# A change to a kernel

A Trainium2 kernel in raw Bass. Each change is traced through the code before it is run; then its result is given, and at the end why.

## The inputs

From the reference program:

~~~python
kernel_name = 'mk_xattn_seq_d2_seqx_r4_1b2e32'
~~~

The reference program's inputs, by name, type and shape:

~~~text
x: float32 [16, 128, 512]
ctx_2048: float32 [16, 128, 512]
mask_BxS2_ik0: int32 [16, 128]
mask_Bx1xSxS2_ff0: float32 [16, 1, 128, 128]
L0_xattn_q_w: float32 [512, 512]
L0_xattn_q_b: float32 [512]
L0_xattn_kv_w: float32 [512, 1024]
L0_xattn_kv_b: float32 [1024]
L0_xattn_out_w: float32 [512, 512]
L0_xattn_out_b: float32 [512]
L0_xattn_postnorm_w: float32 [512]
L0_xattn_mlp_w1: float32 [512, 2048]
L0_xattn_mlp_b1: float32 [2048]
L0_xattn_mlp_w2: float32 [2048, 512]
L0_xattn_mlp_b2: float32 [512]
L1_xattn_Wq: float32 [512, 512]
L1_xattn_bq: float32 [512]
L1_xattn_Wk: float32 [512, 128]
L1_xattn_bk: float32 [128]
L1_xattn_Wv: float32 [512, 128]
L1_xattn_bv: float32 [128]
L1_xattn_Wo: float32 [512, 512]
L1_xattn_bo: float32 [512]
L1_xattn_gamma: float32 [512]
L1_xattn_beta: float32 [512]
~~~

## The kernel

This version passes the check below. Parts that the changes do not touch are left out, as marked.

~~~python
from contextlib import ExitStack
import concourse.bass as bass
from concourse import mybir
F32 = mybir.dt.float32
F32R = mybir.dt.float32r
I32 = mybir.dt.int32
ALU = mybir.AluOpType
ACT = mybir.ActivationFunctionType
AX = mybir.AxisListType
B, R, H = 16, 128, 512
P = 128
KC = H // P
# ... lines 13 to 18 left out
NEWTON = 3
# ... lines 20 to 26 left out
class Walk:
    def __init__(self, per_step):
        self.per_step, self.n, self.it, self.steps = per_step, dict.fromkeys(per_step, 0), None, 0
    def enter(self, it, steps):
        self.it, self.steps, self.entered = it, steps, dict(self.n)
    def leave(self, iterations):
# ... lines 33 to 36 left out
        self.it = None
    def so_far(self, name, slots=1, slot=0):
        before = (self.n[name] - slot + slots - 1) // slots
        if self.it is not None:
            assert self.per_step[name] * self.steps % slots == 0
            before = before + self.it * (self.per_step[name] * self.steps // slots)
# ... lines 43 to 45 left out
        before = self.so_far(name, slots, slot)
# ... lines 47 to 52 left out
class Staging:
# ... lines 54 to 74 left out
    def load(self, sp, u):
        before = self.sharing(u)[:-1]
        if before:
            sp.wait_ge(self.split, self.splits(before[-1] + 1))
        for parts, cols, frm in self.units[u][1]:
            to = self.view(u)[parts]
            sp.dma_start(to if cols is None else to[:, :, cols], frm).then_inc(self.loaded[self.slot(u)], 16)
# ... lines 82 to 87 left out
    def take_lo(self, nc, dve, u, targets):
        for n, (view, (hi, lo)) in enumerate(targets):
            dve.wait_ge(self.hi, self.splits(u) + n + 1)
            nc.vector.tensor_tensor(lo, view(self.view(u)), hi.bitcast(F32), ALU.subtract)\
# ... lines 92 to 94 left out
def split_product(nc, out, stationary, moving, chunks, first=True, last=True):
    for k in range(chunks):
        for a, b in PASSES:
            mm = nc.tensor.matmul(out, stationary(a, k), moving(b, k),
                                  start=first and k == 0 and (a, b) == PASSES[0],
                                  stop=last and k == chunks - 1 and (a, b) == PASSES[-1])
    return mm
def xattn_kernel(nc, x, ctx_rows, key_mask, add_mask, q_w0, q_b0, kv_w0, kv_b0, out_w0, out_b0, post_w0,
                 w1, b1, w2, b2, Wq, bq, Wk, bk, Wv, bv, Wo, bo, gamma, beta, out):
    with ExitStack() as top:
        ident = top.enter_context(nc.sbuf_tensor("ident", [P, P], F32))
        kept_n = nc.dram_tensor("kept_n", [B, P, KC, R], F32, kind="Internal").ap()
        kept_y = nc.dram_tensor("kept_y", [B, R, H], F32, kind="Internal").ap()
        kept_c = nc.dram_tensor("kept_c", [B, 2, P, KC, R], F32, kind="Internal").ap()
# ... lines 109 to 116 left out
        J = [top.enter_context(nc.psum_tensor(f"J{j}", [P, 512], F32)) for j in range(2)]
# ... lines 118 to 139 left out
        ahead = [top.enter_context(nc.sbuf_tensor(f"{name}_1", [P, width], F32))
                 for name, width in (("bq_all", H), ("bo_all", H), ("nw_all", H), ("nb_all", H),
# ... lines 142 to 152 left out
        def load_ahead(sp):
# ... lines 154 to 158 left out
            for s in range(2):
                sp.dma_start(ahead[5 + s][:, :], add_mask[s, 0]).then_inc(loaded[f"mask_loaded{s}"], 16)
                sp.wait_ge(sems["c_stored"][s], 32 * (B // 2))
# ... lines 162 to 171 left out
def attention(nc, top, staging, L, ident, handed, banks, x, ctx_rows, mask, q_b, kv_b, o_b,
              norm_w, norm_b, out):
    S, J, O, T = banks
# ... lines 175 to 178 left out
    def sem(name):
        return top.enter_context(nc.semaphore(f"{name}_{L}"))
# ... lines 181 to 185 left out
    with st:
# ... lines 187 to 195 left out
        nw_all = sb("nw_all", [P, H])
# ... lines 197 to 201 left out
        else:
            nb_all = sb("nb_all", [P, H])
# ... lines 204 to 212 left out
        if L == 0:
            KT = [[sb(f"KT{i}{h}", [P, KC, keys], F32R) for h in HALVES] for i in range(2)]
            V = [sb(f"V{i}", [P, 2, H]) for i in range(2)]
# ... lines 216 to 218 left out
        else:
            Cn = sb("Cn", [P, KW1])
            KT = [[sb(f"KT{i}{h}", [P, 2, R], F32R) for h in HALVES] for i in range(2)]
            V = [sb(f"V{i}", [P, SB, 2, 32]) for i in range(2)]
# ... lines 223 to 229 left out
        res = sb("res", [P, H])
        nrm = sb("nrm", [P, H])
        stat = sb("stat", [P, 16])
        if L == 1:
            three_halves = sb("three_halves", [P, 1])
            fin = [sb(f"fin{i}", [P, H]) for i in range(2)]
        consts_loaded, zeroed, prepared = map(sem, ("consts_loaded", "zeroed", "prepared"))
        if L == 0:
            staging.views = [t[:, 2 * u:2 * u + 2, :].rearrange("p j n -> p (j n)")
                             for t in pr + [pT] for u in range(2)]
            rows_loaded = [sem(f"rows_loaded{i}") for i in range(2)]
        else:
            rows_loaded = sems["y_loaded"]
            c_loaded = [sem(f"c_loaded{i}") for i in range(2)]
            parity_ready, c_hi = sem("parity_ready"), sem("c_hi")
        mask_loaded = [sem(f"mask_loaded{i}") for i in range(2)]
        stored = [sem(f"stored{i}") for i in range(2)]
        J_full = [sem(f"J_full{i}") for i in range(2)]
        J_taken = [sem(f"J_taken{i}") for i in range(2)]
        S_full = [sem(f"S_full{i}") for i in range(SB)]
        S_taken = [sem(f"S_taken{i}") for i in range(SB)]
        O_full, O_taken, T_full, T_taken = map(sem, ("O_full", "O_taken", "T_full", "T_taken"))
        (resid_ready, madd_ready, hT_hi, bank_seen, p_ready, rec_ready, normed,
         aT_hi, q_hi, k_hi, summed, squared, small, guess_ready, newton, root_ready, nrm_ready, scaled, fin_ready) = map(
            sem, ("resid_ready", "madd_ready", "hT_hi", "bank_seen", "p_ready", "rec_ready", "normed",
                  "aT_hi", "q_hi", "k_hi", "summed", "squared", "small", "guess_ready", "newton",
                  "root_ready", "nrm_ready", "scaled", "fin_ready"))
        PER_STEP = dict(J=10 if L == 0 else 5, S=2 * ROUNDS, O=ROUNDS, T=2 - L, entry=1, hT=len(KINDS),
                        pair=2 * ROUNDS, bank=SB * ROUNDS, q=1, k=KC, aT=ROUNDS, done=1, normed=1,
                        newton=4 * NEWTON, c=1, cin=1, cT=1,
                        small=1 + 1 + 2 * NEWTON if L == 0 else 3 + 1)
# ... lines 261 to 433 left out
        def all_entries(eng, w, do):
# ... lines 435 to 439 left out
            with eng.Fori(0, (B - 4) // 2) as it:
                w.enter(it, 2)
                entry(do, it * 2 + 2, 0)
                entry(do, it * 2 + 3, 1)
                w.leave((B - 4) // 2)
            do["handover"]()
            entry(do, B - 2, 0, turned=False)
            entry(do, B - 1, 1, ahead=False, turned=False)
            if L == 1:
                do["norm"](B - 2, 0)
                do["affine"](B - 2, 0)
            do["probs"](B - 1, 1, 1)
            do["values"](B - 1, 1, 1)
            do["output"](B - 1, 1)
            if L == 1:
                do["moments"](B - 1, 1)
                do["root"](B - 1, 1)
            do["norm"](B - 1, 1)
            do["affine"](B - 1, 1)
            do["finish"](B - 1, 1)
            do["store"](B - 1, 1)
        with nc.Block() as block:
            @block.sync
            def _(sp):
# ... lines 464 to 522 left out
                if L == 0:
# ... lines 524 to 528 left out
                    vectors([(bq_all[:, :], q_b), (bo_all[:, :], o_b), (nw_all[:, :], norm_w),
# ... lines 530 to 539 left out
                else:
                    for s in range(2):
                        sp.wait_ge(sems["y_stored"][s], 16 * (B // 2))
                        sp.wait_ge(sems["c_stored"][s], 32 * (B // 2))
                        sp.nop().then_inc(stored[s], 16)
                    load_context(0, 0)
                    load_mask(0, 0)
                    vectors([(bq_all[:, :], q_b), (bo_all[:, :], o_b), (nw_all[:, :], norm_w), (nb_all[:, :], norm_b),
# ... lines 548 to 553 left out
                    def store_out(b, s):
                        sp.wait_ge(fin_ready, b + 1)
                        sp.dma_start(out[b], fin[s][:, :]).then_inc(stored[s], 16)
                    load(0, 0)
                    load(1, 1)
                    with sp.Fori(0, (B - 4) // 2) as it:
                        for s in range(2):
                            load(it * 2 + s + 2, s)
                            store_out(it * 2 + s, s)
                    for b in range(B - 4, B):
                        store_out(b, b % 2)
                    for s in range(2):
                        sp.wait_ge(stored[s], 16 * (B // 2 + 1))
            @block.gpsimd
            def _(pool):
# ... lines 569 to 583 left out
                if L == 1:
                    pool.nop().then_inc(scaled, 1)
                def normalise(b, s, r, pair):
                    slot = r % 2
                    pool.wait_ge(rec_ready, w.event("pair"))
                    for j in (2 * pair, 2 * pair + 1):
                        part = pr[slot][:, j, :].rearrange("p (h k) -> p h k", k=keys)
                        by = rec[slot][:, j * per_bank:(j + 1) * per_bank]
                        pool.tensor_tensor(part, part, by.unsqueeze(2).broadcast_to([P, per_bank, keys]),
                                           ALU.mult).then_inc(normed, 1)
                def residual(b, s):
# ... lines 595 to 598 left out
                    pool.tensor_tensor(resid[s][:, :], natural_rows[s][1], bo_all[:, :], ALU.add)\
                        .then_inc(resid_ready, 1)
                def root(b, s):
                    y, t, h = (stat[:, c:c + 1] for c in (2, 3, 10))
                    pool.wait_ge(guess_ready, b + 1)
                    for _ in range(NEWTON):
                        for to, in0, in1, op in ((t, y, y, ALU.mult), (t, t, h, ALU.mult),
                                                 (t, t, three_halves[:, :], ALU.add), (y, y, t, ALU.mult)):
# ... lines 607 to 609 left out
                def affine(b, s):
                    if L == 1:
                        _, n = w.use("done", 2)
                        pool.wait_ge(nrm_ready, b + 1)
                        pool.wait_ge(stored[s], (n + 1) * 16)
                        pool.tensor_tensor(fin[s][:, :], nrm[:, :], nw_all[:, :], ALU.mult).then_inc(scaled, 1)
                        pool.wait_ge(scaled, b + 2)
                        pool.tensor_tensor(fin[s][:, :], fin[s][:, :], nb_all[:, :], ALU.add)\
                            .then_inc(fin_ready, 1)
                all_entries(pool, w, engine_ops(normalise=normalise, residual=residual, root=root, affine=affine))
            @block.scalar
            def _(act):
# ... lines 622 to 653 left out
                def turn_context(b, s):
# ... lines 655 to 658 left out
                    for a in range(2):
                        last = nc.scalar.activation(KT[s][0][:, a, :], J[j][:, 0:R], ACT.Copy,
                                                    scale=parity[:, a:a + 1])
                    last.then_inc(c_hi, 1)
# ... lines 663 to 665 left out
                def exp(b, s, r, j):
# ... lines 667 to 670 left out
                    for h in range(per_bank):
                        part = pr[slot][:, j, h * keys:(h + 1) * keys]
                        at = slice(j * per_bank + h, j * per_bank + h + 1)
                        last = nc.scalar.activation(part, part, ACT.Exp, bias=nmax[slot][:, at], scale=-1.0,
                                                    accum_out=den[slot][:, at])
                    last.then_inc(p_ready, 1)
# ... lines 677 to 681 left out
                def output(b, s):
                    j, n = w.use("J", 2)
                    if L == 0:
                        act.wait_ge(J_taken[j], n + 1)
                        nc.scalar.activation(nrm[:, :], res[:, :], ACT.Square, accum_out=stat[:, 0:1])\
# ... lines 687 to 700 left out
            def _(dve):
                w = Walk(PER_STEP)
                if L == 1:
                    halves = ident[:, :].rearrange("p (m a d) -> p a m d", a=2, d=DH1)
                    for a in range(2):
                        last = nc.vector.tensor_reduce(parity[:, a:a + 1], halves[:, a], AX.XY, ALU.add)
                        last.then_inc(parity_ready, 1)
# ... lines 708 to 713 left out
                def turn_low(b, s, kind):
                    if L == 0 and kind == 0:
                        _, n = w.use("entry", 2)
                        dve.wait_ge(mask_loaded[s], (n + 1) * 16)
                        nc.vector.tensor_scalar(madd[s][:, 0:R], mrow[s][:, :], 0.0, NEG, ALU.is_equal,
                                                ALU.mult).then_inc(madd_ready, 1)
# ... lines 720 to 722 left out
                    nc.vector.tensor_tensor(hT[1][:, :, of_kind[kind], :],
                                            J[j][:, :].rearrange("p (k r) -> p k r", k=KC),
                                            hT[0][:, :, of_kind[kind], :].bitcast(F32), ALU.subtract)\
                        .then_inc(J_taken[j], 1)
                def query(b, s):
# ... lines 728 to 732 left out
                    if L == 0:
                        nc.vector.tensor_tensor(Qn[:, :], J[j][:, :], bq_all[:, :], ALU.add)\
                            .then_inc(J_taken[j], 1)
                    else:
                        def by_group(t):
                            return t[:, :].rearrange("p (g c d) -> p g c d", c=GROUPS1, d=DH1)
                        nc.vector.tensor_tensor(Qn[:, :].rearrange("p (c g d) -> p g c d", c=GROUPS1, d=DH1),
                                                by_group(J[j]), by_group(bq_all), ALU.add)\
                            .then_inc(J_taken[j], 1)
                def key(b, s, c):
# ... lines 743 to 745 left out
                    nc.vector.scalar_tensor_tensor(KT[s][1][:, c, :], J[j][:, 0:keys], bk_part[:, c, 0:1],
                                                   KT[s][0][:, c, :].bitcast(F32), ALU.add, ALU.subtract)\
                        .then_inc(J_taken[j], 1)
                def context(b, s):
                    j, n = w.use("J", 2)
                    dve.wait_ge(J_full[j], n + 1)
                    nc.vector.tensor_tensor(Cn[:, :], J[j][:, 0:KW1], bc_all[:, 0:KW1], ALU.add)
                    for a in range(2):
                        def heads(t):
                            return t[:, KW1:2 * KW1].rearrange("p (m a d) -> p a m d", a=2, d=DH1)[:, a]
                        last = nc.vector.tensor_tensor(V[s][:, :, a, a * DH1:(a + 1) * DH1],
                                                       heads(J[j]), heads(bc_all), ALU.add)
                    last.then_inc(J_taken[j], 1)
                def value(b, s, kind):
                    j, n = w.use("J", 2)
                    dve.wait_ge(J_full[j], n + 1)
                    nc.vector.tensor_tensor(V[s][:, kind, :], J[j][:, :],
                                            bkv_all[:, :].rearrange("p (f two) -> p f two", two=2)[:, :, 1],
                                            ALU.add).then_inc(J_taken[j], 1)
                def turn_query(b, s):
# ... lines 766 to 768 left out
                    nc.vector.scalar_tensor_tensor(QT[s][1][:, :, :], T[:, :].rearrange("p (k r) -> p k r", k=KC),
                                                   scale, QT[s][0][:, :, :].bitcast(F32), ALU.mult, ALU.subtract)\
                        .then_inc(T_taken, 1)
                def turn_context(b, s):
# ... lines 773 to 775 left out
                    for a in range(2):
                        last = nc.vector.scalar_tensor_tensor(
                            KT[s][1][:, a, :], J[j][:, 0:R], parity[:, a:a + 1],
                            KT[s][0][:, a, :].bitcast(F32), ALU.mult, ALU.subtract)
                    last.then_inc(J_taken[j], 1)
# ... lines 781 to 783 left out
                def mask(b, s, r, pair):
# ... lines 785 to 792 left out
                    for j in (2 * pair, 2 * pair + 1):
                        dve.wait_ge(S_full[j], n + 1)
                        dve.nop().then_inc(bank_seen, 1)
                        for h in range(per_bank):
                            cols = slice(h * keys, (h + 1) * keys)
                            last = nc.vector.tensor_tensor_reduce(
                                pr[slot][:, j, cols], S[j][:, cols], madd[s][:, :], -1.0, FAR, ALU.add,
                                ALU.min, nmax[slot][:, j * per_bank + h:j * per_bank + h + 1])
                        last.then_inc(S_taken[j], 1)
                def normalise(b, s, r, pair):
                    slot = r % 2
                    sums = slice(pair * 2 * per_bank, (pair + 1) * 2 * per_bank)
                    for j in range(2):
                        last = w.event("bank")
                    dve.wait_ge(p_ready, last)
# ... lines 808 to 813 left out
                def values(b, s, r):
# ... lines 815 to 820 left out
                    nc.vector.tensor_tensor(lo, result, hi.bitcast(F32), ALU.subtract).then_inc(O_taken, 1)
                added = []
                def output(b, s):
# ... lines 824 to 827 left out
                    nc.vector.tensor_tensor(res[:, :], J[j][:, :], resid[s][:, :], ALU.add)\
                        .then_inc(J_taken[j], 1)
                def guess():
                    m, y, t, h = (stat[:, c:c + 1] for c in (1, 2, 3, 10))
                    nc.vector.tensor_scalar(h, m, -0.5, None, ALU.mult)
# ... lines 833 to 835 left out
                    nc.vector.tensor_scalar(y.bitcast(I32), t.bitcast(I32), -1.0, float(0x5F3759DF), ALU.mult,
                                            ALU.add).then_inc(guess_ready, 1)
                def newton_steps():
                    y, t, h = (stat[:, c:c + 1] for c in (2, 3, 10))
                    for _ in range(NEWTON):
                        nc.vector.scalar_tensor_tensor(t, y, h, y, ALU.mult, ALU.mult).then_inc(small, 1)
                        dve.wait_ge(small, w.event("small"))
                        nc.vector.scalar_tensor_tensor(y, t, 1.5, y, ALU.add, ALU.mult).then_inc(small, 1)
                        dve.wait_ge(small, w.event("small"))
                def moments(b, s):
                    if L == 1:
                        dve.wait_ge(*added[0])
                        nc.vector.bn_stats(stat[:, 4:10], res[:, :]).then_inc(summed, 1)
                        dve.wait_ge(summed, b + 1)
                        mean_e, var_e, mean_o, var_o, gap, var = (
                            stat[:, c:c + 1] for c in (5, 6, 8, 9, 11, 12))
                        nc.vector.tensor_tensor(stat[:, 0:1], mean_e, mean_o, ALU.add)
                        nc.vector.scalar_tensor_tensor(var, var_e, H * EPS, var_o, ALU.add, ALU.add)
                        nc.vector.tensor_tensor(gap, mean_e, mean_o, ALU.subtract).then_inc(small, 1)
                        dve.wait_ge(small, w.event("small"))
                        nc.vector.tensor_scalar(stat[:, 0:1], stat[:, 0:1], 0.5, None, ALU.mult)
                        nc.vector.scalar_tensor_tensor(stat[:, 13:14], gap, 0.25, gap, ALU.mult, ALU.mult)\
                            .then_inc(small, 1)
                        dve.wait_ge(small, w.event("small"))
                        nc.vector.scalar_tensor_tensor(stat[:, 1:2], var, 1.0 / H, stat[:, 13:14], ALU.mult,
                                                       ALU.add).then_inc(small, 1)
                        dve.wait_ge(small, w.event("small"))
                        guess()
                def norm(b, s):
                    done = w.event("normed")
                    if L == 0:
                        dve.wait_ge(squared, done)
                        nc.vector.tensor_scalar(stat[:, 1:2], stat[:, 0:1], 1.0 / H, EPS, ALU.mult, ALU.add)\
# ... lines 869 to 871 left out
                        dve.wait_ge(guess_ready, done)
                        newton_steps()
                        nc.vector.scalar_tensor_tensor(nrm[:, :], res[:, :], stat[:, 2:3], nw_all[:, :],
                                                       ALU.mult, ALU.mult).then_inc(nrm_ready, 1)
                    else:
                        dve.wait_ge(root_ready, done)
                        dve.wait_ge(scaled, done)
                        nc.vector.tensor_scalar(nrm[:, :], res[:, :], stat[:, 0:1], stat[:, 2:3],
                                                ALU.subtract, ALU.mult).then_inc(nrm_ready, 1)
# ... lines 881 to 889 left out
            def _(pe):
# ... lines 891 to 979 left out
                    pe.wait_ge(O_taken, n)
                    for j in range(SB):
                        pe.wait_ge(S_taken[j], turned[r] + 1)
                    if L == 0:
                        for c in range(RC):
                            for kind in range(2):
                                for j in range(SB):
                                    head = 4 * (RC * r + c) + j
                                    at = (c * 2 + kind) * R
                                    mm = nc.tensor.matmul(O[32 * j:32 * (j + 1), c * R:(c + 1) * R],
                                                          V[s][:, kind, head * DH0:(head + 1) * DH0],
                                                          pT[:, j, at:at + R], start=kind == 0, stop=kind == 1)
                    else:
                        for a in range(2):
                            for j in range(SB):
                                mm = nc.tensor.matmul(O[32 * j:32 * (j + 1), 0:RC * R], V[s][:, j, a, :],
                                                      pT[:, j, a * RC * R:(a + 1) * RC * R],
                                                      start=a == 0, stop=a == 1)
                    mm.then_inc(O_full, 1)
                def output(b, s):
                    pe.wait_ge(O_taken, w.event("done") * ROUNDS)
                    j, n = w.use("J", 2)
                    pe.wait_ge(J_taken[j], n)
                    split_product(nc, J[j][:, :], lambda h, k: aT[s if L else 0][h][:, k, :], lambda h, k: wo[h][:, k, :], KC)\
                        .then_inc(J_full[j], 1)
                def finish(b, s):
                    if L == 0:
                        _, n = w.use("T")
                        pe.wait_ge(T_taken, n)
                        pe.wait_ge(nrm_ready, w.so_far("done"))
                        for k in range(KC):
                            mm = nc.tensor.transpose(T[:, k * R:(k + 1) * R], nrm[:, k * P:(k + 1) * P], ident[:, :])
                        mm.then_inc(T_full, 1)
                all_entries(pe, w, engine_ops(weights_ready=weights_ready, turn=turn, query=query, key=key, value=value,
                                              turn_query=turn_query, context=context, turn_context=turn_context,
                                              scores=scores, probs=probs, values=values, output=output,
                                              finish=finish, projected=projected))
class Entry:
    def __init__(self, n, it=None):
# ... lines 1019 to 1024 stand in the diff
        fixed = self.n * per + more
        return fixed if self.it is None else self.it * (2 * per) + fixed
    def uses(self, per):
        fixed = (self.n // 2 + 1) * per
        return fixed if self.it is None else self.it * per + fixed
    def index(self):
        return self.n if self.it is None else self.it * 2 + self.n
def wait(eng, sem, value):
    if not isinstance(value, int) or value > 0:
        eng.wait_ge(sem, value)
def at(b, ahead, operation, *which):
    e = b.plus(ahead)
    if e.exists():
        operation(e, *which)
def all_periods(eng, period):
    for n in range(-2, 4):
        period(Entry(n))
    with eng.Fori(0, (B - 6) // 2) as it:
        period(Entry(4, it))
        period(Entry(5, it))
    for n in range(B - 2, B + 2):
        period(Entry(n))
def second_attention(nc, top, staging, ident, handed, banks, mask, weights, ahead, cT0, loaded, out):
    S, G, O, T = banks
    PT = (O, T)
    (_, kept_y, kept_c), _, y_rows, sems = handed
    STEPS, EIGHT = ROUNDS * SB, 2 * SB
    scale = float(DH1) ** -0.5
    KW1 = KV1 * DH1
    st = ExitStack()
    def sb(name, shape, dt=F32):
        return st.enter_context(nc.sbuf_tensor(f"{name}_1", shape, dt))
    def sem(name):
        return top.enter_context(nc.semaphore(f"{name}_1"))
    with st:
        wq, wo, wc = weights
        bq_all, bo_all, nw_all, nb_all, bc_all = ahead[:5]
        madd = ahead[5:]
        parity = sb("parity", [P, 2])
        three_halves = sb("three_halves", [P, 1])
        cT = [cT0, [sb(f"cT1{h}", [P, KC, R], F32R) for h in HALVES]]
        resid = [sb(f"resid{i}", [P, H]) for i in range(2)]
        hT = [sb(f"hT{h}", [P, KC, R], F32R) for h in HALVES]
        Qn = sb("Qn", [P, H])
        QT = [[sb(f"QT{i}{h}", [P, KC, R], F32R) for h in HALVES] for i in range(2)]
        Cn = sb("Cn", [P, KW1])
        KT = [[sb(f"KT{i}{h}", [P, 2, R], F32R) for h in HALVES] for i in range(2)]
        V = [sb(f"V{i}", [P, SB, 2, 32]) for i in range(2)]
        pr = [sb(f"pr{k}", [P, 2 * RC, R]) for k in range(STEPS)]
        nmax = [sb(f"nmax{k}", [P, 2 * RC]) for k in range(STEPS)]
        den = [sb(f"den{r}", [P, RC * EIGHT]) for r in range(ROUNDS)]
        rec = [sb(f"rec{r}", [P, RC * EIGHT]) for r in range(ROUNDS)]
        wide = [sb(f"wide{r}", [P, RC * EIGHT, DH1]) for r in range(ROUNDS)]
        pT = [sb(f"pT{r}", [P, SB, RC, 2, R]) for r in range(ROUNDS)]
        an = [sb(f"an{r}", [P, RC * R]) for r in range(ROUNDS)]
        inv = [sb(f"inv{r}", [P, RC * R]) for r in range(ROUNDS)]
        aT = [[sb(f"aT{i}{h}", [P, KC, R], F32R) for h in HALVES] for i in range(2)]
        res, nrm = sb("res", [P, H]), sb("nrm", [P, H])
        stat = sb("stat", [P, 16])
        fin = [sb(f"fin{i}", [P, H]) for i in range(2)]
        y_loaded = sems["y_loaded"]
        consts_loaded = loaded["consts_loaded"]
        mask_loaded, c_loaded = ([loaded[f"{n}{i}"] for i in range(2)] for n in ("mask_loaded", "c_loaded"))
        prepared, parity_ready = map(sem, ("prepared", "parity_ready"))
        stored = [sem(f"stored{i}") for i in range(2)]
        turned, q_full, qt_full, c_full, ct_full, s_full, o_full, out_full = map(
            sem, ("turned", "q_full", "qt_full", "c_full", "ct_full", "s_full", "o_full", "out_full"))
# ... lines 1092 to 1098 stand in the diff
        summed, small, guess_ready, nrm_ready = map(sem, ("summed", "small", "guess_ready", "nrm_ready"))
        a_hi, a_ready, resid_ready, newton, root_ready, scaled, fin_ready = map(
            sem, ("a_hi", "a_ready", "resid_ready", "newton", "root_ready", "scaled", "fin_ready"))
        SMALL = 3
        HOME = dict(turn=1, query=1, turn_query=1, context=0, turn_context=0, inverse0=1, inverse1=0, values0=0,
                    values1=0, output=1)
        ORDER = (("inverse1", -1), ("turn_query", 1), ("values1", -1), ("turn", 2), ("context", 1), ("output", -1),
                 ("turn_context", 1), ("inverse0", 0), ("values0", 0), ("query", 2))
        EMPTIED = dict(turn=(h_ready, 1, 1), query=(q_added, 1, 1), turn_query=(q_ready, 1, 1), context=(c_ready, 1, 1),
                       turn_context=(k_ready, 1, 1), inverse0=(r_spread, 2, 1), inverse1=(r_spread, 2, 2),
                       values0=(a_scaled, 2, 1), values1=(a_scaled, 2, 2), output=(res_ready, 1, 1))
        def bank(use):
            return G[HOME[use]]
        with nc.Block() as block:
            @block.sync
            def _(sp):
                def load_context(e):
                    wait(sp, c_full, e.count(1, -1))
                    for h in range(2):
                        sp.dma_start(cT[e.s][h][:, :, :].bitcast(F32), kept_c[e.index(), h])\
                            .then_inc(c_loaded[e.s], 16)
                def load_mask(e):
                    wait(sp, masked, e.count(STEPS, -STEPS))
                    sp.dma_start(madd[e.s][:, :], mask[e.index(), 0]).then_inc(mask_loaded[e.s], 16)
                def load_rows(e):
                    sp.wait_ge(resid_ready, e.count(1, -1))
                    sp.wait_ge(turned, e.count(1, -1))
                    sp.dma_start(y_rows[e.s][:, :], kept_y[e.index()]).then_inc(y_loaded[e.s], 16)
                def store(e):
                    sp.wait_ge(fin_ready, e.count(1, 1))
                    sp.dma_start(out[e.index()], fin[e.s][:, :]).then_inc(stored[e.s], 16)
                def first_two(e):
                    return e.it is None and e.n < 2
                def period(b):
                    if not first_two(b.plus(2)):
                        at(b, 2, load_context)
                    if not first_two(b.plus(2)):
                        at(b, 2, load_rows)
                    if not first_two(b.plus(2)):
                        at(b, 2, load_mask)
                    at(b, -2, store)
                for s in range(2):
                    sp.wait_ge(sems["y_stored"][s], 16 * (B // 2))
                    sp.nop().then_inc(stored[s], 16)
                load_context(Entry(1))
                all_periods(sp, period)
                for s in range(2):
                    sp.wait_ge(stored[s], 16 * (B // 2 + 1))
            @block.gpsimd
            def _(pool):
                for s in range(2):
                    pool.memset(V[s][:, :, :, :], 0.0).then_inc(prepared, 1)
                pool.memset(three_halves[:, :], 1.5).then_inc(prepared, 1)
                pool.wait_ge(prepared, 3)
                pool.wait_ge(consts_loaded, 96)
                pool.nop().then_inc(scaled, 1)
                def residual(e):
                    wait(pool, res_ready, e.count(1, -1))
                    pool.wait_ge(y_loaded[e.s], e.uses(16))
                    pool.tensor_tensor(resid[e.s][:, :], y_rows[e.s][:, :], bo_all[:, :], ALU.add)\
                        .then_inc(resid_ready, 1)
                def attended(e, r):
                    if r == 0:
                        wait(pool, out_full, e.count(1, -1))
                    hi, lo = (t[:, RC * r:RC * (r + 1), :].rearrange("p c r -> p (c r)") for t in aT[e.s])
                    pool.wait_ge(a_scaled, e.count(ROUNDS, r + 1))
                    pool.nop().then_inc(a_seen, 1)
                    pool.tensor_copy(hi, an[r][:, :]).then_inc(a_hi, 1)
                    pool.wait_ge(a_hi, e.count(ROUNDS, r + 1))
                    pool.tensor_tensor(lo, an[r][:, :], hi.bitcast(F32), ALU.subtract).then_inc(a_ready, 1)
                def widen(e, r):
                    pool.wait_ge(rec_ready, e.count(ROUNDS, r + 1))
                    wait(pool, r_full, e.count(ROUNDS, r - 1))
                    pool.nop().then_inc(rec_seen, 1)
# ... lines 1173 to 1178 stand in the diff
                    for _ in range(NEWTON):
                        for to, in0, in1, op in ((t, y, y, ALU.mult), (t, t, h, ALU.mult),
                                                 (t, t, three_halves[:, :], ALU.add), (y, y, t, ALU.mult)):
                            step += 1
                            pool.tensor_tensor(to, in0, in1, op).then_inc(newton, 1)
# ... lines 1184 to 1189 stand in the diff
                    pool.wait_ge(scaled, e.count(1, 2))
                    pool.tensor_tensor(fin[e.s][:, :], fin[e.s][:, :], nb_all[:, :], ALU.add).then_inc(fin_ready, 1)
                def period(b):
                    at(b, -1, attended, 0)
                    at(b, -1, widen, 1)
                    at(b, -2, root)
                    at(b, -1, attended, 1)
                    at(b, -2, affine)
                    at(b, 0, widen, 0)
                    at(b, 1, residual)
                all_periods(pool, period)
            @block.scalar
            def _(act):
                def turn(e):
                    act.wait_ge(turned, e.count(1, 1))
                    nc.scalar.activation(hT[0][:, :, :], bank("turn")[:, :].rearrange("p (k r) -> p k r", k=KC), ACT.Copy)\
                        .then_inc(h_hi, 1)
                def turn_query(e):
                    act.wait_ge(qt_full, e.count(1, 1))
                    nc.scalar.activation(QT[e.s][0][:, :, :], bank("turn_query")[:, :].rearrange("p (k r) -> p k r", k=KC),
                                         ACT.Copy, scale=scale).then_inc(q_hi, 1)
                def turn_context(e):
                    act.wait_ge(ct_full, e.count(1, 1))
                    for a in range(2):
                        last = nc.scalar.activation(KT[e.s][0][:, a, :], bank("turn_context")[:, 0:R], ACT.Copy,
                                                    scale=parity[:, a:a + 1])
                    last.then_inc(k_hi, 1)
                def exp(e, k):
                    r, j = k // SB, k % SB
                    act.wait_ge(masked, e.count(STEPS, k + 1))
                    if j == 0:
                        wait(act, rec_ready, e.count(ROUNDS, r - 1))
                    for i in range(2 * RC):
                        at = (i // 2) * EIGHT + 2 * j + i % 2
                        last = nc.scalar.activation(pr[k][:, i, :], pr[k][:, i, :], ACT.Exp, bias=nmax[k][:, i:i + 1],
                                                    scale=-1.0, accum_out=den[r][:, at:at + 1])
                    last.then_inc(exped, 1)
                def copy(e, k):
                    r, j = k // SB, k % SB
                    act.wait_ge(p_full[k % 2], e.count(SB, k // 2 + 1))
# ... lines 1230 to 1256 left out
            def _(dve):
                halves = ident[:, :].rearrange("p (m a d) -> p a m d", a=2, d=DH1)
                for a in range(2):
                    nc.vector.tensor_reduce(parity[:, a:a + 1], halves[:, a], AX.XY, ALU.add).then_inc(parity_ready, 1)
                def turn(e):
                    dve.wait_ge(h_hi, e.count(1, 1))
                    nc.vector.tensor_tensor(hT[1][:, :, :], bank("turn")[:, :].rearrange("p (k r) -> p k r", k=KC),
                                            hT[0][:, :, :].bitcast(F32), ALU.subtract).then_inc(h_ready, 1)
                def query(e):
# ... lines 1266 to 1268 left out
                    nc.vector.tensor_tensor(Qn[:, :].rearrange("p (c g d) -> p g c d", c=GROUPS1, d=DH1),
                                            by_group(bank("query")), by_group(bq_all), ALU.add).then_inc(q_added, 1)
                def turn_query(e):
                    dve.wait_ge(q_hi, e.count(1, 1))
                    nc.vector.scalar_tensor_tensor(QT[e.s][1][:, :, :], bank("turn_query")[:, :].rearrange("p (k r) -> p k r", k=KC),
                                                   scale, QT[e.s][0][:, :, :].bitcast(F32), ALU.mult, ALU.subtract)\
                        .then_inc(q_ready, 1)
                def context(e):
# ... lines 1277 to 1279 left out
                    nc.vector.tensor_tensor(Cn[:, :], bank("context")[:, 0:KW1], bc_all[:, 0:KW1], ALU.add)
                    for a in range(2):
                        last = nc.vector.tensor_tensor(V[e.s][:, :, a, a * DH1:(a + 1) * DH1],
                                                       heads(bank("context"), a), heads(bc_all, a), ALU.add)
                    last.then_inc(c_ready, 1)
                def turn_context(e):
                    dve.wait_ge(k_hi, e.count(1, 1))
                    for a in range(2):
                        last = nc.vector.scalar_tensor_tensor(
                            KT[e.s][1][:, a, :], bank("turn_context")[:, 0:R], parity[:, a:a + 1],
                            KT[e.s][0][:, a, :].bitcast(F32), ALU.mult, ALU.subtract)
                    last.then_inc(k_ready, 1)
                def mask_max(e, k):
                    j = k % SB
                    if k == 0:
                        dve.wait_ge(mask_loaded[e.s], e.uses(16))
# ... lines 1296 to 1298 left out
                    dve.nop().then_inc(scores_seen, 1)
                    for i in range(2 * RC):
                        last = nc.vector.tensor_tensor_reduce(
                            pr[k][:, i, :], S[j][:, i * R:(i + 1) * R], madd[e.s][:, :], -1.0, FAR, ALU.add, ALU.min,
                            nmax[k][:, i:i + 1])
                    last.then_inc(masked, 1)
                def invert(e, r):
                    dve.wait_ge(exped, e.count(STEPS, SB * r + SB))
                    wait(dve, rec_wide, e.count(ROUNDS, r - 1))
                    nc.vector.reciprocal(rec[r][:, :], den[r][:, :]).then_inc(rec_ready, 1)
                def copy(e, k):
                    r, j = k // SB, k % SB
                    dve.wait_ge(p_full[k % 2], e.count(SB, k // 2 + 1))
                    wait(dve, o_full, e.count(ROUNDS, r - 1))
                    nc.vector.tensor_copy(pT[r][:, j, :, :, :].rearrange("p c a k -> p (c a k)"), PT[k % 2][:, :])\
                        .then_inc(copied[k % 2], 1)
                def attended(e, r):
                    dve.wait_ge(o_full, e.count(ROUNDS, r + 1))
                    wait(dve, a_ready, e.count(ROUNDS, r - 1))
                    dve.wait_ge(r_spread, e.count(ROUNDS, r + 1))
                    nc.vector.tensor_tensor(an[r][:, :], bank(f"values{r}")[:, 0:RC * R], inv[r][:, :], ALU.mult)\
                        .then_inc(a_scaled, 1)
                def output(e):
                    dve.wait_ge(out_full, e.count(1, 1))
                    wait(dve, nrm_ready, e.count(1))
                    dve.wait_ge(resid_ready, e.count(1, 1))
                    nc.vector.tensor_tensor(res[:, :], bank("output")[:, :], resid[e.s][:, :], ALU.add).then_inc(res_ready, 1)
                def moments(e):
                    m, y, t, h = (stat[:, c:c + 1] for c in (1, 2, 3, 10))
                    dve.wait_ge(res_ready, e.count(1, 1))
                    nc.vector.bn_stats(stat[:, 4:10], res[:, :]).then_inc(summed, 1)
                    dve.wait_ge(summed, e.count(1, 1))
                    dve.nop().then_inc(moments_seen, 1)
                    nc.vector.bn_aggr(stat[:, 0:2], stat[:, 4:10]).then_inc(small, 1)
                    dve.wait_ge(small, e.count(SMALL, 1))
                    nc.vector.tensor_scalar(stat[:, 11:12], m, EPS, None, ALU.add).then_inc(small, 1)
                    dve.wait_ge(small, e.count(SMALL, 2))
                    nc.vector.tensor_scalar(h, stat[:, 11:12], -0.5, None, ALU.mult)
                    nc.vector.tensor_scalar(t.bitcast(I32), stat[:, 11:12].bitcast(I32), 1, None,
                                            ALU.logical_shift_right).then_inc(small, 1)
# ... lines 1339 to 1345 stand in the diff
                                            ALU.subtract, ALU.mult).then_inc(nrm_ready, 1)
                def period(b):
                    at(b, 0, mask_max, 1)
                    at(b, -1, attended, 0)
                    at(b, 0, mask_max, 2)
                    at(b, -1, copy, 6)
                    at(b, -1, invert, 1)
                    at(b, 0, mask_max, 3)
                    at(b, 1, query)
                    at(b, -2, moments)
                    at(b, 0, copy, 0)
                    at(b, 1, turn_query)
                    at(b, 0, mask_max, 4)
                    at(b, -1, attended, 1)
                    at(b, 0, mask_max, 5)
                    at(b, 2, turn)
                    at(b, 0, mask_max, 6)
                    at(b, 1, context)
                    at(b, -2, norm)
                    at(b, 0, invert, 0)
                    at(b, 0, mask_max, 7)
                    at(b, 0, copy, 2)
                    at(b, 1, turn_context)
                    at(b, 0, copy, 3)
                    at(b, -1, output)
                    at(b, 0, copy, 4)
                    at(b, 1, mask_max, 0)
                dve.wait_ge(consts_loaded, 96)
                dve.wait_ge(prepared, 3)
                all_periods(dve, period)
            @block.tensor
            def _(pe):
                def free(use, e):
                    at_ = [name for name, _ in ORDER].index(use)
                    b = e.plus(-ORDER[at_][1])
                    for back in range(1, 3 * len(ORDER)):
                        periods, n = divmod(at_ - back, len(ORDER))
                        name, ahead = ORDER[n]
                        user = b.plus(periods + ahead)
# ... lines 1385 to 1388 left out
                def turn(e):
                    pe.wait_ge(y_loaded[e.s], e.uses(16))
# ... lines 1391 to 1406 left out
                def context(e):
                    pe.wait_ge(c_loaded[e.s], e.uses(32))
# ... lines 1409 to 1435 left out
                def inverse(e, r):
                    free(f"inverse{r}", e)
                    pe.wait_ge(rec_wide, e.count(ROUNDS, r + 1))
# ... lines 1439 to 1486 left out
def mlp(nc, top, staging, handed, S, J, x, b1, b2, up, load_ahead, late):
    (kept_n, kept_y, _), n_in, y_rows, sems = handed
    PAIRS, PR = B // 2, 2 * R
# ... lines 1490 to 1494 left out
    def sem(name):
        return top.enter_context(nc.semaphore(f"{name}_m"))
    with st:
# ... lines 1498 to 1505 left out
        consts_loaded = sem("consts_loaded")
        J_full = [sem(f"J_full{i}") for i in range(2)]
        J_taken = [sem(f"J_taken{i}") for i in range(2)]
        A_full = [sem(f"A_full{i}") for i in range(4)]
        A_taken = [sem(f"A_taken{i}") for i in range(4)]
        resid_loaded = [sem(f"resid_loaded{t}") for t in range(2)]
        resid_ready = [sem(f"resid_ready{t}") for t in range(2)]
        n_hi, n_split, g_hi, g_split = map(sem, ("n_hi", "n_split", "g_hi", "g_split"))
# ... lines 1514 to 1522 left out
        def all_pairs(eng, w, prepare, pair):
            prepare(0, 0)
            pair(0, 0, True, True)
            with eng.Fori(0, (PAIRS - 2) // 2) as it:
                w.enter(it, 2)
                pair(it * 2 + 1, 1, True, False)
                pair(it * 2 + 2, 0, True, False)
                w.leave((PAIRS - 2) // 2)
            pair(PAIRS - 1, 1, False, False)
        with nc.Block() as block:
            @block.sync
            def _(sp):
# ... lines 1535 to 1552 left out
                for s in range(2):
                    sp.wait_ge(sems["n_stored"][s], 16 * (B // 2))
# ... lines 1555 to 1562 left out
                with sp.Fori(0, (PAIRS - 2) // 2) as it:
                    load_residual(it * 2 + 1, 1, it + 2)
                    load_n(it * 2 + 2)
                    load_residual(it * 2 + 2, 0, it + 2)
                    load_n(it * 2 + 3)
# ... lines 1568 to 1575 left out
            def _(pool):
                pool.wait_ge(consts_loaded, 32)
                with pool.Fori(0, PAIRS) as i:
                    for t in range(2):
                        pool.wait_ge(resid_loaded[t], i * 16 + 16)
                        pool.tensor_tensor(resid[t][:, :], resid[t][:, :], b2_all[:, :], ALU.add)\
# ... lines 1582 to 1610 left out
            def _(dve):
# ... lines 1612 to 1614 left out
                def prepare(i, t):
                    dve.wait_ge(n_hi, w.event("n"))
                    nc.vector.tensor_tensor(nT[t][1][:, :, :], n_in[:, :, :],
                                            nT[t][0][:, :, :].bitcast(F32), ALU.subtract).then_inc(n_split, 1)
                def pair(i, t, ahead, first):
# ... lines 1620 to 1622 left out
                    for f in range(FC):
# ... lines 1624 to 1627 left out
                        nc.vector.tensor_tensor(gs[slot][1][:, :], g[slot][:, :], gs[slot][0][:, :].bitcast(F32),
                                                ALU.subtract).then_inc(g_split, 1)
# ... lines 1630 to 1634 left out
                    for r in range(2):
# ... lines 1636 to 1640 left out
                        nc.vector.tensor_tensor(y_out[r][:, :], S[bank][:, :], resid[r][:, :], ALU.add)\
# ... lines 1642 to 1681 left out
_OUTS = [((B, R, H), "float32")]
# ... lines 1683 to 1699 left out
~~~

## The check

Each version is built for the chip and then run in the instruction-level simulator with its race detector on. The run must end, and the outputs must be finite and agree with the reference within bounds. A version can fail by a data race, a semaphore race, a deadlock, NaN or inf, wrong values, a read of memory that it has not written, or a refusal by the build. The simulator fills memory that was never written with NaN and refuses most reads of bytes that still belong to an earlier tile.

## Change 1, to the kernel above

~~~diff
--- before.py
+++ after.py
@@ -1019,6 +1019,8 @@
         self.n, self.it, self.s = n, it, n % 2
     def plus(self, d):
         return Entry(self.n + d, self.it)
+    def last(self):
+        return self.it is None and self.n == B - 1
     def exists(self):
         return self.it is not None or 0 <= self.n < B
     def count(self, per, more=0):
@@ -1092,7 +1094,7 @@
         p_full, copied = ([sem(f"{n}{i}") for i in range(2)] for n in ("p_full", "copied"))
         r_full, r_spread = map(sem, ("r_full", "r_spread"))
         a_seen, rec_seen, moments_seen, scores_seen = map(sem, ("a_seen", "rec_seen", "moments_seen", "scores_seen"))
-        rec_wide = sem("rec_wide")
+        rec_wide, last_step = sem("rec_wide"), sem("last_step")
         h_hi, q_hi, k_hi, exped = map(sem, ("h_hi", "q_hi", "k_hi", "exped"))
         h_ready, q_added, q_ready, c_ready, k_ready, masked, rec_ready, a_scaled, res_ready = map(
             sem, ("h_ready", "q_added", "q_ready", "c_ready", "k_ready", "masked", "rec_ready", "a_scaled", "res_ready"))
@@ -1173,6 +1175,8 @@
                     pool.tensor_copy(wide[r][:, :, :], rec[r][:, :].unsqueeze(2).broadcast_to([P, RC * EIGHT, DH1]))\
                         .then_inc(rec_wide, 1)
                 def root(e):
+                    if e.last():
+                        return
                     y, t, h = (stat[:, c:c + 1] for c in (2, 3, 10))
                     pool.wait_ge(guess_ready, e.count(1, 1))
                     step = 0
@@ -1184,6 +1188,8 @@
                             pool.wait_ge(newton, e.count(4 * NEWTON, step))
                     pool.nop().then_inc(root_ready, 1)
                 def affine(e):
+                    if e.last():
+                        return
                     pool.wait_ge(nrm_ready, e.count(1, 1))
                     pool.wait_ge(stored[e.s], e.uses(16))
                     pool.tensor_tensor(fin[e.s][:, :], nrm[:, :], nw_all[:, :], ALU.mult).then_inc(scaled, 1)
@@ -1339,7 +1345,26 @@
                     dve.wait_ge(small, e.count(SMALL, 3))
                     nc.vector.tensor_scalar(y.bitcast(I32), t.bitcast(I32), -1.0, float(0x5F3759DF), ALU.mult,
                                             ALU.add).then_inc(guess_ready, 1)
+                    if e.last():
+                        finish_last(e)
+                def finish_last(e):
+                    y, t, h = (stat[:, c:c + 1] for c in (2, 3, 10))
+                    dve.wait_ge(guess_ready, e.count(1, 1))
+                    for step in range(NEWTON):
+                        nc.vector.scalar_tensor_tensor(t, y, h, y, ALU.mult, ALU.mult).then_inc(last_step, 1)
+                        dve.wait_ge(last_step, 2 * step + 1)
+                        nc.vector.scalar_tensor_tensor(y, t, 1.5, y, ALU.add, ALU.mult).then_inc(last_step, 1)
+                        dve.wait_ge(last_step, 2 * step + 2)
+                    dve.wait_ge(scaled, e.count(1, 1))
+                    dve.wait_ge(stored[e.s], e.uses(16))
+                    nc.vector.scalar_tensor_tensor(nrm[:, :], res[:, :], stat[:, 0:1], nw_all[:, :],
+                                                   ALU.subtract, ALU.mult).then_inc(last_step, 1)
+                    dve.wait_ge(last_step, 2 * NEWTON + 1)
+                    nc.vector.scalar_tensor_tensor(fin[e.s][:, :], nrm[:, :], y, nb_all[:, :],
+                                                   ALU.mult, ALU.add).then_inc(fin_ready, 1)
                 def norm(e):
+                    if e.last():
+                        return
                     dve.wait_ge(root_ready, e.count(1, 1))
                     dve.wait_ge(scaled, e.count(1, 1))
                     nc.vector.tensor_scalar(nrm[:, :], res[:, :], stat[:, 0:1], stat[:, 2:3],
~~~

### Trace

1. Hunks in order.
 - Hunk 1 adds `Entry.last()`, true when `it is None` and `n == 15`.
 - Hunk 2 adds the semaphore `last_step`.
 - Hunks 3 and 4 make pool `root` and `affine` return for entry 15. This drops its `newton`, `root_ready`, `scaled` and `fin_ready` increments and its waits on `guess_ready`, `newton`, `nrm_ready`, `stored`, `scaled`.
 - Hunk 5 adds `finish_last` on the Vector queue at the end of `moments`. It touches `stat`, `res`, `nrm`, `nw_all`, `nb_all`, `fin[1]`, `last_step` and `fin_ready`.
 - Hunk 6 makes `norm` return for entry 15, dropping one `nrm_ready` increment and its waits on `root_ready` and `scaled`.

2. Which entry meets `last()`? `all_periods` runs n = -2..3, then the loop with Entry(4, it) and Entry(5, it) for it = 0..4, then n = 14..17. With offset -2, the loop entries keep `it`, so `last()` is false there. After it, offsets give 12, 13, 14, 15. Only period 17 meets entry 15, and all engines agree on it. Both `root` and `affine` on pool, and `norm` and `moments` on Vector, use offset -2, so the same entry is cut on both sides.

3. Do any remaining waits need the removed increments? `nrm_ready` now ends at 15. `output` waits `e.count(1)`, at most 15, and pool `affine(14)` waits 15, so both are met. `root_ready` ends at 15 and `norm(14)` waits 15. `scaled` ends at 1 + 15 = 16; `affine(14)` waits `e.count(1, 2)` = 16, and `finish_last` waits `e.count(1, 1)` = 16. `newton` for entry 15 had only pool as its printed reader. `guess_ready` reaches 16 by Vector's own increment. No wait is stranded among printed lines; lines 1230 to 1256 and 1439 to 1486 are left out, and nothing is guessed about them.

4. Does the store of entry 15 end? `fin_ready` receives 15 increments from pool (entries 0..14) and one from Vector, total 16. `store(15)` waits 16. `stored[1]` has 16 from the nop plus 7 stores (1, 3, ..., 13), which is 128; `e.uses(16)` = (7 + 1) * 16 = 128. The closing wait is 16 * 9 = 144, met after store 15. No deadlock arises.

5. Newton on Vector: is each same-engine read after write covered? The Trainium skill page on the Vector engine says its DRAIN does not make such a read safe. y is written by the op that increments `guess_ready`, waited at 16. h was written before the t op that raises `small` to the waited count, and queue order is strict FIFO. For step 0, `last_step` is waited at 1 and 2; step 1 at 3 and 4; step 2 at 5 and 6. The `nrm` op makes 7, and the wait is 2 * 3 + 1 = 7. Each is covered.

6. Arithmetic: h = -0.5 m. `(y * h) * y` gives t = -0.5 m y². `(t + 1.5) * y` is the Newton step, the same as pool's four ops. Then `(res - mean) * nw`, then `(nrm * y) + nb`. This equals the old `((res - mean) * y) * nw + nb` up to rounding. y still names `stat[:, 2:3]`. The mean column came from `bn_aggr`, waited through `small`. Shapes are [P, 512] with [P, 1] scalars, all in SBUF and all fp32, and the same instruction form is used elsewhere on this engine. `nw_all` and `nb_all` are covered by `dve.wait_ge(consts_loaded, 96)`.

7. Can the new `nrm` write overtake pool's read for entry 14? That read is the multiply that increments `scaled` to 16, and `finish_last` waits 16. Closed. Can the `fin[1]` write overtake an earlier use? Pool's add for entry 13 gives `fin_ready` 14, store 13 follows, and its completion makes `stored[1]` 128. That assumes `fin_ready` 14 is counted only from pool, tested next.

8. `fin_ready` now has two incrementing engines. Is Vector's single increment ordered after pool's fifteenth? Pool in `affine(14)` runs:
 `fin[0] <- nrm * nw_all`, `scaled` becomes 16;
 `pool.wait_ge(scaled, e.count(1, 2))`, value 16;
 `fin[0] <- fin[0] + nb_all`, `fin_ready` += 1.
 Vector in `finish_last` also proceeds from `scaled >= 16`. From that moment pool's add and Vector's two ops run side by side. Vector's remaining gates are `stored[1] >= 128` and `last_step >= 7`. The first speaks of store 13, the second of Vector itself; neither speaks of pool's add for entry 14.

9. Which wait is exposed? SP issues `store(14)` behind `sp.wait_ge(fin_ready, 15)`. After entry 13, `fin_ready` is 14. It becomes 15 either by pool's add for entry 14 or by Vector's write of `fin[1]` for entry 15. If Vector's increment comes first, SP starts the DMA out of `fin[0]` while pool may still be writing it. A 512-element pool add has two inputs and is about twice as slow as Vector per element by the Trainium skill's GPSIMD page, so two Vector ops and one pool add are of similar length.

10. Is there another path that orders them? After period 16 pool has no further work for entry 15: in period 17 `attended` and `widen` name entry 16, which does not exist, and `root` and `affine` return. Formerly entry 15's `root_ready` followed pool's add in pool's program and its `fin_ready` came from the same queue; both are gone. `resid_ready` and `a_ready` for entry 15 are at or before period 16. `attended(15, 1)` on pool sits before `affine(14)` in period 16, so `out_full`, which gates Vector's `output(15)`, cannot carry the later add. Nor does `store(14)`, as Vector waits `stored[1]`, while entry 14 increments `stored[0]`. No printed line orders the increments.

11. Step 7's assumption: Vector's increment waits for `stored[1]` 128, hence after SP's wait for 14 passed. So only the wait for 15 is exposed. The new `last_step` has a single engine for its increments and waits, so it is clean. Whether one more semaphore fits cannot be summed from printed lines.

12. Weighing: values, counts and memory orders of `nrm` and `fin[1]` hold. The fault is the `fin_ready` wait for 15, which increments from pool or Vector can meet with nothing between them. In an actual schedule the pool add probably lands first, so values would be right, but the semaphore check looks at ordering. The forecast is a semaphore race, with the possible `fin[0]` data race being its consequence.

Verdict before the run: it fails with a semaphore race (chance of passing: 14 in 100).

### Result

The version failed with a semaphore race.

~~~text
SemaphoreRace: DVE (I-7895) increments semaphore 238:fin_ready_1 from 15 to 16 and is not ordered after SP (I-5830)'s wait for it >= 15, which can be met by Pool (I-6318) (incremented it to 15) and also by this update: on hardware the wait may pass after either.
~~~

## Trying a fix

Steps 8 and 9 found this: DVE I-7895 is the last write in `finish_last`, Pool I-6318 the add of `affine(14)`, SP I-5830 the wait of `store(14)`, for 15 on `fin_ready_1`. Vector must count Pool's fifteenth increment before adding its own.

~~~diff
--- before.py
+++ after.py
@@ -1361,4 +1361,5 @@
                                                    ALU.subtract, ALU.mult).then_inc(last_step, 1)
                     dve.wait_ge(last_step, 2 * NEWTON + 1)
+                    dve.wait_ge(fin_ready, e.count(1))
                     nc.vector.scalar_tensor_tensor(fin[e.s][:, :], nrm[:, :], y, nb_all[:, :],
                                                    ALU.mult, ALU.add).then_inc(fin_ready, 1)
~~~

For entry 15 `e.count(1)` is 15, the number of Pool's increments. Vector's increment to 16 then comes after all that `store(14)` counts, so that wait can only be met by Pool. Pool's add for entry 14 needs `scaled` at 16 and nothing from `finish_last`, so the new wait closes no cycle. Totals stay at 16. The remaining risk is a second fault that this message hid; the other printed waits of `finish_last` look ordered. Chance of passing: 90 in 100.

The patched version passed the check.

The pass confirms the cure in the simulator, with no second fault behind it; the patched version was not run on a chip. "Vector must count Pool's fifteenth increment" is too strong: a separate semaphore for entry 15, waited on by `store`, would also do. The wait gives up the overlap of Vector's last write to `fin[1]` with Pool's add into `fin[0]`; that data did not need it. No other printed place shows the slip.

## Why change 1 failed

A wait for at least a count tolerates a later increment that is ordered after the wait, or after every increment the wait counted; ordered after neither, it races if the wait can also be met by it in place of a counted one. The race detector applies this rule. Before the change one Pool queue made every increment of `fin_ready`. A chip can be harmed, because the failing code lets SP send `fin[0]` to `out` while Pool is still adding `nb_all`.

The trace in hindsight. The forecast was right, by the right cause. Steps 8 and 9 decided it, and step 10 ruled out another ordering path. Step 1 is false in its count: "Hunk 6 makes `norm` return for entry 15"; the diff has five hunks, and the `norm` lines belong to the fifth. Step 6 is false in "h = -0.5 m": h is computed from `stat[:, 11:12]`, which is m + EPS, so h = -0.5 (m + EPS) and t = -0.5 (m + EPS) y²; the match with Pool's ops is untouched, since both read the same h. Step 8 says too much in "From that moment pool's add and Vector's two ops run side by side": nothing orders them against each other, but when `scaled` reaches 16 Vector may still have `output(15)`, `moments(15)` and the Newton steps ahead of those two ops. Step 10 is loose on `widen`: in period 17 its round 1 names entry 16 and its round 0 names entry 17, and neither exists. The recounted values hold: `stored[1]` 128, `scaled` 16, `nrm_ready` 15, closing wait 144. The possible race on `fin[0]`, named in step 12, is a consequence of the same wait and is absent from the patched version. The pass settles the doubts about stranded waits and semaphore space for the simulator and build. The timing remark in step 9 is a guess that no run tested.

To carry over. When a step that raises a counting semaphore moves to another engine, check against each wait that does not count the new increment that this increment is ordered after the wait, or after every increment the wait counted; a shared start gate such as `scaled` at 16 does not order the two finishes.
